# A change to a kernel

A Trainium2 kernel in raw Bass. Each change is traced through the code before it is run; then its result is given, and at the end why.

## The inputs

From the reference program:

~~~python
kernel_name = 'mk_xattn_ffn_d4_seqx_r8_039bb1'
~~~

The reference program's inputs, by name, type and shape:

~~~text
x: float32 [32, 128, 128]
ctx_768: float32 [32, 77, 96]
mask_BxS2_bk0: bool [32, 77]
L0_xattn_q_w: float32 [128, 128]
L0_xattn_q_b: float32 [128]
L0_xattn_kv_w: float32 [96, 256]
L0_xattn_kv_b: float32 [256]
L0_xattn_proj_w: float32 [128, 128]
L0_xattn_proj_b: float32 [128]
L0_ffn_gamma: float32 [128]
L0_ffn_beta: float32 [128]
L0_ffn_Wg: float32 [8, 128]
L0_ffn_bg: float32 [8]
L0_ffn_W1: float32 [8, 512, 128]
L0_ffn_b1: float32 [8, 512]
L0_ffn_W2: float32 [8, 128, 512]
L0_ffn_b2: float32 [8, 128]
L1_xattn_Wq: float32 [128, 1024]
L1_xattn_Wk: float32 [96, 1024]
L1_xattn_Wv: float32 [96, 1024]
L1_xattn_Wo: float32 [1024, 128]
L1_xattn_bo: float32 [128]
L1_ffn_Wg: float32 [128, 24]
L1_ffn_W1: float32 [24, 128, 512]
L1_ffn_b1: float32 [24, 512]
L1_ffn_W2: float32 [24, 512, 128]
L1_ffn_b2: float32 [24, 128]
L1_ffn_ln_hid_w: float32 [4, 512]
L1_ffn_ln_hid_b: float32 [4, 512]
L1_ffn_ln_out_w: float32 [128]
L1_ffn_ln_out_b: float32 [128]
L2_xattn_ln_x_g: float32 [96]
L2_xattn_ln_x_b: float32 [96]
L2_xattn_ln_l_g: float32 [128]
L2_xattn_ln_l_b: float32 [128]
L2_xattn_qn_g: float32 [64]
L2_xattn_kn_g: float32 [64]
L2_xattn_Wq: float32 [128, 128]
L2_xattn_Wkv: float32 [256, 96]
L2_xattn_Wlkv: float32 [256, 128]
L2_xattn_Wo: float32 [128, 128]
L2_xattn_bo: float32 [128]
L2_ffn_router_w: float32 [8, 128]
L2_ffn_w1: float32 [8, 128, 512]
L2_ffn_w2: float32 [8, 512, 128]
L3_xattn_Wq: float32 [128, 512]
L3_xattn_Wk: float32 [96, 512]
L3_xattn_Wv: float32 [96, 512]
L3_xattn_Wo: float32 [512, 128]
L3_xattn_bo: float32 [128]
L3_ffn_Wq: float32 [128, 128]
L3_ffn_bq: float32 [128]
L3_ffn_Wk: float32 [128, 128]
L3_ffn_bk: float32 [128]
L3_ffn_Wv: float32 [128, 128]
L3_ffn_bv: float32 [128]
L3_ffn_Wo: float32 [128, 128]
L3_ffn_bo: float32 [128]
L3_ffn_gW: float32 [128, 8]
L3_ffn_gb: float32 [8]
L3_ffn_W1: float32 [8, 128, 256]
L3_ffn_b1: float32 [8, 256]
L3_ffn_W2: float32 [8, 256, 128]
L3_ffn_b2: float32 [8, 128]
L3_ffn_ln1_g: float32 [128]
L3_ffn_ln1_b: float32 [128]
L3_ffn_ln2_g: float32 [128]
L3_ffn_ln2_b: float32 [128]
~~~

## The kernel

This version passes the check below. Parts that the changes do not touch are left out, as marked.

~~~python
from contextlib import ExitStack
import numpy as np
import concourse.bass as bass
from concourse import mybir
F32 = mybir.dt.float32
U8 = mybir.dt.uint8
U32 = mybir.dt.uint32
ALU = mybir.AluOpType
ACT = mybir.ActivationFunctionType
AX_X = mybir.AxisListType.X
P = 128
NBATCH = 32
NTURN = NBATCH // 4
NKEY = 77
CTX = 96
# ... lines 16 to 18 left out
        self.eng, self.sem, self.turn, self.length, self.count = eng, sem, turn, length, 0
# ... lines 20 to 25 left out
class Net:
    def __init__(self, nc, ctx):
        self.nc, self.ctx = nc, ctx
        self.semaphores = []
    def sb(self, name, shape, dt=F32):
        return self.ctx.enter_context(self.nc.sbuf_tensor(name, shape, dt))
    def sem(self, name):
        self.semaphores.append(self.nc.alloc_semaphore(name))
        return self.semaphores[-1]
# ... lines 35 to 39 left out
def wide_attention_stage(nc, net, spec, w, pre, kept, ready, early, post=None):
    name, heads, hd = spec["name"], spec["heads"], 64
    scale = float(hd) ** -0.5
    inner, NK, U = heads * hd, NKEY, 8
    NC, HU = inner // P, heads // U
    NU, TU = NBATCH * HU, 4 * HU
    VAR = HU
    singly = HU > 1
    with ExitStack() as ctx:
        def sb(n, shape, dt=F32):
            return ctx.enter_context(nc.sbuf_tensor(f"{name}_{n}", shape, dt))
        def sem(n):
            return net.sem(f"{name}_{n}")
# ... lines 53 to 55 left out
        wqT, wkT, wv, wo, bo = (w[k] for k in ("wqT", "wkT", "wv", "wo", "bo"))
        context = net.context
        a = sb("a", [CTX, heads, P]) if ready < NTURN else None
# ... lines 59 to 62 left out
        keys = [early.keys, sb("keys1", [P, heads, 4, NK])]
        vals = [early.vals, sb("vals1", [NK, 4, inner])]
        soft = [sb(f"soft{i}", [P, U, NK]) for i in range(4)]
# ... lines 66 to 68 left out
        probsT = [sb(f"probsT{i}", [NK, U, P]) for i in range(2)]
# ... lines 70 to 80 left out
        fetched = [sem(f"fetched{i}") for i in range(2)]
        chain, products_ps, a_ready = sem("chain"), sem("products_ps"), sem("a_ready")
        var_ready, rstd_ready, normed, biased = sem("var_ready"), sem("rstd_ready"), sem("normed"), sem("biased")
        job_ps, keys_out, act_out = sem("job_ps"), sem("keys_out"), sem("act_out")
        scores_ready, max_ready, shifted = sem("scores_ready"), sem("max_ready"), sem("shifted")
# ... lines 86 to 107 stand in the diff
        def outs_by(job):
# ... lines 109 to 114 stand in the diff
            dve.wait_ge(combined, b + 1)
            link = Link(dve, first_chain, b, 2)
            link(dve.bn_stats(stats[:, b, :], x[:, b, :]))
            link(dve.bn_aggr(mean_var[:, b, :], stats[:, b, :]))
            dve.tensor_scalar(rstd[:, b:b + 1], mean_var[:, b, 1:2], EPS, None, ALU.add).then_inc(first_var, 1)
# ... lines 120 to 129 left out
        def first_take(act, b):
            act.wait_ge(first_turned, b + 1)
            act.copy(xT[0][:, b * P:(b + 1) * P], first_bank[b][:, 0:P]).then_inc(first_tokens, 1)
# ... lines 133 to 153 left out
        def take_keys(dve, t, j):
            what, k = kind((t, j)), number[(t, j)]
            if what not in ("k", "l"):
                return
            dve.wait_ge(job_ps, k + 1)
            if what == "l":
# ... lines 160 to 166 stand in the diff
                dve.wait_ge(gathered[g % 8], (g // 8 + 1) * 2 * 16)
            else:
                dve.wait_ge(mixed, g + 1)
            dve.scalar_tensor_tensor(x[:, g, :], got[g % 8][k][:, :], pre["routed"].gate[:, k, g:g + 1],
                                     x[:, g, :], ALU.mult, ALU.add).then_inc(combined if k else mixed, 1)
        def combined_at(n):
            m = n // HU
            if n % HU:
# ... lines 175 to 177 left out
        def var_at(n):
            if singly and n < TU:
                return 1 if n == 2 * HU else None
            return n // TU + 1 if n % TU == VAR and n // TU + 1 < NTURN else None
        def normalize_at(n):
            if singly and n < TU:
                return 1 if n == 2 * HU + 1 else None
            return n // TU + 1 if n % TU == VAR + HU and n // TU + 1 < NTURN else None
# ... lines 186 to 201 left out
        def pick(dve, picks, t, step):
# ... lines 203 to 206 left out
            if step == 0:
                dve.wait_ge(keys_out, outs_by((t, "l"))[0])
# ... lines 209 to 220 left out
        def maximum(dve, n):
            ps = score_ps[:, :, 0:4 * NK].rearrange("p r (j k) -> p r j k", j=4)
            dve.wait_ge(scores_ready, n + 1)
            dve.tensor_reduce(mx[n % 2][:, :].rearrange("p (r j) -> p r j", r=2), ps, AX_X, ALU.max).then_inc(max_ready, 1)
        def shift(dve, n):
            ps = score_ps[:, :, 0:4 * NK].rearrange("p r (j k) -> p r j k", j=4)
            dve.wait_ge(max_ready, n + 1)
            top = mx[n % 2][:, :].rearrange("p (r j) -> p r j", r=2).unsqueeze(3).to_broadcast([P, 2, 4, NK])
# ... lines 229 to 241 left out
        def take_others(act, t, j):
            what, k = kind((t, j)), number[(t, j)]
            if what in ("k", "l"):
                return
            act.wait_ge(job_ps, k + 1)
            bank = prep_bank[k % 2]
# ... lines 248 to 261 stand in the diff
            act.activation(flat, flat, ACT.Exp, scale=scale).then_inc(exp_done, 1)
        def rest_exponents(act, t):
            act.wait_ge(less_top, t + 1)
            act.activation(rest[:, :, :], rest[:, :, :], ACT.Exp).then_inc(rest_done, 1)
        def take_turned(act, n, i):
            act.wait_ge(turned, 2 * n + i + 1)
            act.copy(probsT[n % 2][:, 4 * i:4 * i + 4, :],
                     turn_bank[i][0:NK, :].rearrange("p (m t) -> p m t", m=4)).then_inc(turned_out, 1)
        def take_attention(act, n):
            act.wait_ge(values_done, n + 1)
            act.copy(attnT[n % 2][:, :, :], out_bank[:, :].rearrange("p (c t) -> p c t", c=4)).then_inc(attnT_ready, 1)
# ... lines 273 to 275 left out
        def add_bias(pool, t):
            after_normalize(pool, t)
            to = x[:, 4 * t:4 * t + 4, :]
            pool.tensor_tensor(to, to, bo[:, :].unsqueeze(1).to_broadcast([P, 4, P]), ALU.add).then_inc(biased, 1)
# ... lines 280 to 289 left out
        def weigh(pool, n):
            pool.wait_ge(inv_ready, n + 1)
            tile = soft[n % 4][:, :, :]
            pool.tensor_tensor(tile, tile, rinv[n % 2][:, :].unsqueeze(2).to_broadcast([P, U, NK]),
                               ALU.mult).then_inc(probs_ready, 1)
        def do_job(pe, t, j):
            what, k = kind((t, j)), number[(t, j)]
            if k >= 2:
                by_dve, by_act = outs_by(order[k - 2])
                pe.wait_ge(keys_out, by_dve) if kind(order[k - 2]) in ("k", "l") else pe.wait_ge(act_out, by_act)
            bank = prep_bank[k % 2]
            if what == "t":
# ... lines 302 to 304 left out
                last.then_inc(job_ps, 1)
                return
            if what == "l":
                pe.wait_ge(act_out, outs_by((t, "t"))[1])
                for b in range(4):
# ... lines 310 to 316 stand in the diff
                    last = pe.transpose(bank[:, b * P:(b + 1) * P], xn[t % 2][:, b, :], ident[:, :])
# ... lines 318 to 325 stand in the diff
            t, b = g // 4, g % 4
            pe.wait_ge(shifted, n)
            if t == 0 and u == 0:
                pe.wait_ge(first_tokens, b + 1)
# ... lines 330 to 336 stand in the diff
                last = pe.matmul(score_ps[:, i, 0:4 * NK], xT[t % 2][:, b * P:(b + 1) * P],
                                 keys[t % 2][:, U * u + 4 * i:U * u + 4 * i + 4, b, :], start=True, stop=True)
            last.then_inc(scores_ready, 1)
        def turn_unit(pe, n, i):
            if i == 0:
# ... lines 342 to 346 left out
            for m in range(4):
                last = pe.transpose(turn_bank[i][0:NK, m * P:(m + 1) * P], soft[n % 4][:, 4 * i + m, :], ident[:, :])
            last.then_inc(turned, 1)
        def values(pe, n):
            g, u = n // HU, n % HU
            t, b = g // 4, g % 4
            pe.wait_ge(turned_out, 2 * n + 2)
# ... lines 354 to 361 stand in the diff
                                 vals[t % 2][:, b, h * 64:(h + 1) * 64], probsT[n % 2][:, m, :], start=True, stop=True)
            last.then_inc(values_done, 1)
        def project(pe, n):
            g, u = n // HU, n % HU
            pe.wait_ge(attnT_ready, n + 1)
            if u == 0:
                pe.wait_ge(added, g)
            for c in range(4):
                last = pe.matmul(proj_bank[:, 0:P], attnT[n % 2][:, c, :], wo[:, 4 * u + c, :],
                                 start=(u == 0 and c == 0), stop=(u == HU - 1 and c == 3))
            if u == HU - 1:
# ... lines 373 to 375 left out
        def _(sp):
            def fetch(t):
                if t >= 2:
                    sp.wait_ge(values_done, (t - 1) * TU)
                for u in range(HU):
                    sp.dma_start(keys[t % 2][:, U * u:U * u + U, :, :], kept["keys"][t, u, :, :, :, :]).then_inc(fetched[t % 2], 16)
                    sp.dma_start(vals[t % 2][:, :, 512 * u:512 * u + 512], kept["vals"][t, u, :, :, :]).then_inc(fetched[t % 2], 16)
            if post and post["fill"]:
                fill_zeros(net, None, sp)
            if ready > 1:
# ... lines 386 to 391 stand in the diff
            gather(pool, 1)
            if not singly:
                for g in range(2, 6):
                    gather(pool, g)
            for b in range(4):
# ... lines 397 to 404 left out
            for n in range(NU + TAIL):
                t, i = n // TU, n % TU
# ... lines 407 to 410 left out
                if post and n >= place_of(0) and (n - place_of(0)) % TU == 0:
                    invert_done(pool, (n - place_of(0)) // TU)
                if i == 2 * HU and t + 1 < NTURN:
                    add_bias(pool, t + 1)
                if n % HU == 0:
                    m = n // HU
# ... lines 417 to 421 left out
        def _(dve):
            picks = [Link(dve, pick_chain, t, 12) for t in range(NTURN)] if post else None
            for i in range(NC // 4 if ready < NTURN else 0):
                for odd in range(2):
                    dve.wait_ge(products_ps, NC // 4)
                    dve.tensor_copy(a[:, 8 * i + odd:8 * i + 8:2, :],
                                    net.banks[2 * i + odd][0:CTX, :].rearrange("p (h d) -> p h d", h=4)).then_inc(a_ready, 1)
# ... lines 429 to 439 left out
            for n in range(NU + TAIL):
                g, u = n // HU, n % HU
                t, i = n // TU, n % TU
# ... lines 443 to 463 left out
                if post and n >= place_of(0) and (n - place_of(0)) % TU == 0:
                    dve.wait_ge(added, 4 * ((n - place_of(0)) // TU + 1))
# ... lines 466 to 536 left out
def packed_attention_stage(nc, net, spec, w, later=None, first=None, behind=None):
    name, kind = spec["name"], spec["kind"]
    heads, hd = 16, 8
    scale = float(hd) ** -0.5
    own = kind == "self"
    NK, KD = (P, P) if own else (NKEY, CTX)
    with ExitStack() as ctx:
        def sb(n, shape, dt=F32):
            return ctx.enter_context(nc.sbuf_tensor(f"{name}_{n}", shape, dt))
        def sem(n):
            return net.sem(f"{name}_{n}")
# ... lines 548 to 552 left out
        wq, wk, wv, wo, bo, bq, bk, bv = (w[k] for k in ("wq", "wk", "wv", "wo", "bo", "bq", "bk", "bv"))
        diag, context = net.diag, net.context
# ... lines 555 to 559 left out
        vals = [sb(f"vals{i}", [NK, 4, heads, 32]) for i in range(2)]
# ... lines 561 to 579 left out
        turned, turned_out, values_done = sem("turned"), sem("turned_out"), sem("values_done")
# ... lines 581 to 614 left out
        def divide(dve, g):
            dve.wait_ge(values_done, g + 1)
# ... lines 617 to 624 left out
        def take_tokens(act, t):
            act.wait_ge(xT_ps, t + 1)
            act.copy(xT[:, :], prep_bank[:, :]).then_inc(xT_out, 1)
# ... lines 628 to 635 left out
        def take_queries(act, t):
            act.wait_ge(q_ps, t + 1)
            act.activation(qT[t % 2][:, :], prep_bank[:, :], ACT.Identity, bias=bq[:, 0:1]).then_inc(q_out, 1)
# ... lines 639 to 649 left out
        def take_turned(act, g, u):
            act.wait_ge(turned, g * 4 + u + 1)
            act.copy(probsT[g % 2][:, 4 * u:4 * u + 4, :],
                     turn_bank[u % 2][0:NK, :].rearrange("p (m t) -> p m t", m=4)).then_inc(turned_out, 1)
        def take_attention(act, g):
            act.wait_ge(values_done, g + 1)
            act.activation(attnT[:, :], out_bank[:, 0:P], ACT.Identity, bias=bv[:, 0:1]).then_inc(attnT_ready, 1)
# ... lines 657 to 659 left out
        def add_bias(pool, t):
# ... lines 661 to 666 left out
            pool.tensor_tensor(to, to, bo[:, :].unsqueeze(1).to_broadcast([P, 4, P]), ALU.add).then_inc(biased, 1)
# ... lines 668 to 684 left out
        def queries_job(pe, t):
            pe.wait_ge(k_out, t + 1)
            pe.matmul(prep_bank[:, :], wq[:, :], xT[:, :], start=True, stop=True).then_inc(q_ps, 1)
# ... lines 688 to 712 left out
        def values(pe, g):
# ... lines 714 to 730 left out
            last.then_inc(values_done, 1)
# ... lines 732 to 734 left out
        def project(pe, g):
            pe.wait_ge(attnT_ready, g + 1)
            pe.matmul(out_bank[:, P:2 * P], attnT[:, :], wo[:, 0, :], start=True, stop=True).then_inc(proj_done, 1)
        block = ctx.enter_context(nc.Block())
        if later:
# ... lines 740 to 743 left out
            def _(sp):
                def load_tokens(t):
                    sp.dma_start(x[:, 4 * t:4 * t + 4, :], first["x"][:, 4 * t:4 * t + 4, :]).then_inc(x_loaded[t], 16)
# ... lines 747 to 758 left out
        def _(pool):
            pool.memset(vals[0][:, :, :, :], 0.0).then_inc(zeroed, 1)
# ... lines 761 to 768 left out
            if first:
                pool.wait_ge(first_loaded, 16 * len(first["loads"]))
            add_bias(pool, 0)
            pool.memset(vals[1][:, :, :, :], 0.0).then_inc(zeroed, 1)
# ... lines 773 to 786 left out
        def _(dve):
            variances(dve, 0)
            if first:
                dve.wait_ge(first_loaded, 16 * len(first["loads"]))
            dve.tensor_scalar(bk_diag[:, :], diag[:, :], bk[:, 0:1], None, ALU.mult).then_inc(bias_masked, 1)
            if own:
                dve.wait_ge(bias_ps, 1)
                dve.tensor_tensor(bo[:, :], bo[:, :], out_bank[:, P:2 * P], ALU.add).then_inc(bias_ready, 1)
# ... lines 795 to 858 left out
        def _(pe):
            if first:
                pe.wait_ge(first_loaded, 16 * len(first["loads"]))
# ... lines 862 to 901 left out
class Early:
    def __init__(self, nc, net, ctx, name, heads, kept):
        self.keys = ctx.enter_context(nc.sbuf_tensor(f"{name}_keys0", [P, heads, 4, NKEY], F32))
        self.vals = ctx.enter_context(nc.sbuf_tensor(f"{name}_vals0", [NKEY, 4, 64 * heads], F32))
        self.net, self.name, self.kept, self.units = net, name, kept, heads // 8
    def fetch(self, sp):
        self.fetched = self.net.sem(f"{self.name}_fetched_early")
        for u in range(self.units):
            sp.dma_start(self.keys[:, 8 * u:8 * u + 8, :, :], self.kept["keys"][0, u, :, :, :, :]).then_inc(self.fetched, 16)
            sp.dma_start(self.vals[:, :, 512 * u:512 * u + 512], self.kept["vals"][0, u, :, :, :]).then_inc(self.fetched, 16)
    def end(self, sp):
        sp.wait_ge(self.fetched, 32 * self.units)
class Latent:
    def __init__(self, nc, net, ctx, t):
        def sb(n, shape, dt=F32):
            return ctx.enter_context(nc.sbuf_tensor(f"L2_{n}", shape, dt))
        self.keys = sb("keys", [P, NBATCH, NKEY + P])
# ... lines 919 to 921 left out
        self.wo = sb("wo", [P, P]); self.bo = sb("bo", [P, P])
# ... lines 923 to 931 left out
class ContextKeys:
    def __init__(self, nc, net, ctx, latent, t):
        def sb(n, shape, dt=F32):
            return ctx.enter_context(nc.sbuf_tensor(f"L2c_{n}", shape, dt))
        def sem(n):
            return net.sem(f"L2c_{n}")
# ... lines 938 to 1023 left out
    def act(self, act, e):
# ... lines 1025 to 1043 left out
        if j is not None:
            if j >= 2:
                act.wait_ge(self.summed, j - 1)
            for i, bank in enumerate((self.pair_bank, self.turn_bank)):
                ps = bank[0:NKEY, :].rearrange("p (b f) -> p b f", b=2)
                act.wait_ge(self.pair_ready, 2 * j + i + 1)
                act.copy(latent.values[:, 4 * j + 2 * i:4 * j + 2 * i + 2, :], ps[:, :, P:2 * P]).then_inc(self.v_out, 1)
# ... lines 1051 to 1088 left out
def latent_stage(nc, net, latent, before, behind):
    heads, NK, R = 2, NKEY + P, 4
    with ExitStack() as ctx:
        def sb(n, shape, dt=F32):
            return ctx.enter_context(nc.sbuf_tensor(f"L2x_{n}", shape, dt))
        def sem(n):
            return net.sem(f"L2x_{n}")
        x, ident = net.x, net.ident
        keys, wqkv = latent.keys, latent.wqkv
# ... lines 1098 to 1120 left out
        job_ps, keys_out, act_out = sem("job_ps"), sem("keys_out"), sem("act_out")
# ... lines 1122 to 1125 left out
        turned, turned_out, values_done = sem("turned"), sem("turned_out"), sem("values_done")
# ... lines 1127 to 1131 left out
        def jobs_at(n, place):
            t, i = n // 4, n % 4
            found = [(t + lag, j) for j, (lag, *at) in places.items() if at == [i, place] and 0 <= t + lag < NTURN]
# ... lines 1135 to 1140 left out
        def by_dve(job):
            return job[1] in ("k", "l")
        def outs_by(job):
            some = [by_dve(j) for j in order[:number[job] + 1]]
            return sum(some), len(some) - sum(some)
# ... lines 1146 to 1221 left out
        def take_job(dve, job):
            if not by_dve(job):
                return
            t, what = job
# ... lines 1226 to 1249 left out
        def maximum(dve, n):
            dve.wait_ge(scores_ready, n + 1)
            dve.tensor_reduce(mx[n % 2][:, :], score_ps[:, :, 0:NK], AX_X, ALU.max).then_inc(max_ready, 1)
# ... lines 1253 to 1265 left out
        def take_others(act, job):
            if by_dve(job):
                return
            t, what = job
# ... lines 1270 to 1272 left out
            if what == "t":
                act.copy(lT[:, :], bank[:, :]).then_inc(act_out, 1)
            elif what == "x":
                act.activation(xT[:, :], bank[:, :], ACT.Identity, scale=latent.lat_g[:, 0:1],
                               bias=latent.lat_b[:, 0:1]).then_inc(act_out, 1)
            elif what == "q":
                act.copy(qT[t % 2][:, :], bank[:, :]).then_inc(act_out, 1)
            else:
                b = int(what[1])
                if t >= R and b == 0:
                    act.wait_ge(values_done, 4 * (t - R + 1))
                act.copy(raw[t % R][:, b, :], bank[:, 0:3 * P]).then_inc(act_out, 1)
                if b == 3:
                    act.wait_ge(act_out, outs_by(job)[1])
# ... lines 1287 to 1307 left out
        def take_turned(act, n):
# ... lines 1309 to 1311 left out
            act.copy(probs_ctx[n % 2][:, :, :], ps[0:NKEY, 2:4, :]).then_inc(turned_out, 1)
        def take_attention(act, n):
            act.wait_ge(values_done, n + 1)
            act.copy(attnT[n % 2][:, :], out_bank[:, 0:P]).then_inc(attnT_ready, 1)
# ... lines 1316 to 1333 left out
        def add_bias(pool, t):
            pool.wait_ge(normed, t + 1)
            to = x[:, 4 * t:4 * t + 4, :]
            pool.tensor_tensor(to, to, latent.bo[:, :].unsqueeze(1).to_broadcast([P, 4, P]), ALU.add).then_inc(biased, 1)
# ... lines 1338 to 1340 left out
        def do_job(pe, job):
            t, what = job
            k = number[job]
            if k >= 2:
                dve_outs, act_outs = outs_by(order[k - 2])
                pe.wait_ge(keys_out, dve_outs) if by_dve(order[k - 2]) else pe.wait_ge(act_out, act_outs)
# ... lines 1347 to 1351 left out
            elif what == "l":
                pe.wait_ge(act_out, outs_by((t, "t"))[1])
# ... lines 1354 to 1365 left out
            else:
                b = int(what[1])
                if b == 0:
                    pe.wait_ge(act_out, outs_by((t, "x"))[1])
                last = pe.matmul(bank[:, 0:3 * P], xT[:, b * P:(b + 1) * P], wqkv[:, :], start=True, stop=True)
            last.then_inc(job_ps, 1)
        def scores(pe, n):
            t, b = n // 4, n % 4
            pe.wait_ge(shifted, n)
            if b == 0:
                pe.wait_ge(keys_out, outs_by((t, "k"))[0])
                pe.wait_ge(act_out, outs_by((t, "q"))[1])
# ... lines 1378 to 1392 left out
        def values(pe, n):
# ... lines 1394 to 1401 left out
            last.then_inc(values_done, 1)
        def project(pe, n):
            pe.wait_ge(attnT_ready, n + 1)
            pe.wait_ge(added, n)
            pe.matmul(proj_bank[:, 0:P], attnT[n % 2][:, :], latent.wo[:, :], start=True, stop=True).then_inc(proj_done, 1)
# ... lines 1407 to 1493 left out
def best(dve, link, net, scores, n, experts, top, hot, least):
    shape = [P, n, experts]
    index = net.index64[:, 0:experts].unsqueeze(1).to_broadcast(shape)
# ... lines 1497 to 1503 left out
    link(dve.scalar_tensor_tensor(tiles["left"], tiles["hot"][0], -3e38, logits, ALU.mult, ALU.add))
    best(dve, link, net, tiles["left"], n, experts, tiles["top"][1], tiles["hot"][1], tiles["least"])
TOP_TWO_LINKS = 11
class Final:
    def __init__(self, nc, ctx, t):
        def sb(n, shape):
            return ctx.enter_context(nc.sbuf_tensor(f"L3f_{n}", shape, F32))
# ... lines 1511 to 1540 left out
def final_moe_stage(nc, net, final, out_dram, ctx):
    E, FC = 8, 2
    NU = NTURN * E
    parts = [(0, 1), (1, 2), (2, 4), (4, 8)]
    part_of = [next(q for q, (lo, hi) in enumerate(parts) if lo <= e < hi) for e in range(E)]
    def sb(n, shape, dt=F32):
        return ctx.enter_context(nc.sbuf_tensor(f"L3f_{n}", shape, dt))
    def sem(n):
        return net.sem(f"L3f_{n}")
# ... lines 1550 to 1559 left out
                 hot=[sb(f"hot{i}", [P, 4, E])[:, :, :] for i in range(2)], left=sb("left", [P, 4, E])[:, :, :])
# ... lines 1561 to 1618 left out
        to, shape = base[t % 3][:, :, :], [P, 4, P]
# ... lines 1620 to 1631 left out
    def take_gates(act, t):
# ... lines 1633 to 1636 left out
        act.copy(gatesT[t % 2][:, :], gate_bank[0:E, :]).then_inc(gatesT_ready, 1)
# ... lines 1638 to 1643 left out
        bank = turn_bank if t else gate_bank
# ... lines 1645 to 1670 left out
    def run(ctx):
        def sb(n, shape, dt=F32):
            return ctx.enter_context(nc.sbuf_tensor(f"L3f_{n}", shape, dt))
# ... lines 1674 to 1731 left out
        def take_sum(act, t):
# ... lines 1733 to 1735 left out
            act.copy(yT[:, :], y_bank[t % 2][:, :]).then_inc(yT_ready, 1)
# ... lines 1737 to 1858 left out
class Routed:
    def __init__(self, nc, ctx, name, tiles, xn=None, wide=0):
        def sb(n, shape, dt=F32):
            return ctx.enter_context(nc.sbuf_tensor(f"{name}_{n}", shape, dt))
# ... lines 1863 to 1871 left out
class Chosen:
    def __init__(self, nc, ctx, name, experts):
        def sb(n, shape):
            return ctx.enter_context(nc.sbuf_tensor(f"{name}_{n}", shape, F32))
# ... lines 1876 to 1878 left out
class KeysAhead:
    def __init__(self, nc, net, ctx, name, w, heads, kept, banks, pieces, sets=2):
        def sb(n, shape, dt=F32):
            return ctx.enter_context(nc.sbuf_tensor(f"{name}_{n}", shape, dt))
        def sem(n):
            return net.sem(f"{name}_{n}")
# ... lines 1885 to 1887 left out
        self.keys = [sb(f"keys{i}", [P, 8, 4, NKEY]) for i in range(sets)]
        self.vals = [sb(f"vals{i}", [NKEY, 4, 512]) for i in range(sets)]
# ... lines 1890 to 1901 left out
    def act_products(self, act):
        for i in range(self.rounds):
            act.wait_ge(self.products_ps, i + 1)
            for odd in range(2):
                act.copy(self.a[:, 8 * i + odd:8 * i + 8:2, :],
                         self.banks[odd][0:CTX, :].rearrange("p (h d) -> p h d", h=4)).then_inc(self.a_out, 1)
# ... lines 1908 to 1923 left out
    def act_piece(self, act, k, jobs):
        if k >= self.sets and 0 in jobs:
            act.wait_ge(self.stored[k % self.sets], 32 * (k // self.sets))
        for j in jobs:
# ... lines 1928 to 1933 left out
            else:
                act.copy(self.vals[k % self.sets][:, j - 8, :], bank[0:NKEY, :]).then_inc(self.out, 1)
    def sp_piece(self, sp, k):
        t, u = self.pieces[k]
        sp.wait_ge(self.out, 12 * (k + 1))
        sp.dma_start(self.kept["keys"][t, u, :, :, :, :], self.keys[k % self.sets][:, :, :, :]).then_inc(self.stored[k % self.sets], 16)
        sp.dma_start(self.kept["vals"][t, u, :, :, :], self.vals[k % self.sets][:, :, :]).then_inc(self.stored[k % self.sets], 16)
# ... lines 1941 to 1943 left out
def route(nc, net, name, E, capacity, routed, logits, beside=None, first=0, lead=0, chosen=None):
    grouped, wide = capacity is not None, routed.wide
    whole_sum = grouped or wide
    with ExitStack() as ctx:
        def sb(n, shape, dt=F32):
            return ctx.enter_context(nc.sbuf_tensor(f"{name}r_{n}", shape, dt))
        def sem(n):
            return net.sem(f"{name}r_{n}")
        B, W = NBATCH, E * NBATCH
# ... lines 1953 to 1955 left out
        left = sb("left", [P, E, B]); count = [sb(f"count{i}", [P, E, B]) for i in range(2)]
# ... lines 1957 to 1971 left out
        found, high_ready, low_ready, tokens_ps, kept = (
            sem("found"), sem("high_ready"), sem("low_ready"), sem("tokens_ps"), sem("kept"))
# ... lines 1974 to 1995 left out
        def _(act):
# ... lines 1997 to 2010 left out
            for b in range(B):
                if b % BC == 0:
                    act.wait_ge(found, b // BC + 1)
# ... lines 2014 to 2016 left out
        def _(dve):
# ... lines 2018 to 2108 left out
            for c in range(CHUNKS):
                bs = slice(c * BC, (c + 1) * BC)
                dve.tensor_tensor(high[:, bs, :, :], net.iota[:, 0:H].unsqueeze(1).unsqueeze(1).to_broadcast([P, BC, 2, H]),
                                  tile_f[:, bs, :].unsqueeze(3).to_broadcast([P, BC, 2, H]),
                                  ALU.is_equal).then_inc(found, 1)
# ... lines 2114 to 2168 left out
def chunk_experts(nc, net, w1_dram, w2_dram, routed, rows_dram, early):
    E, FC, N = 8, 4, 4
    with ExitStack() as ctx:
        def sb(n, shape, dt=F32):
            return ctx.enter_context(nc.sbuf_tensor(f"L2e_{n}", shape, dt))
        def sem(n):
            return net.sem(f"L2e_{n}")
# ... lines 2176 to 2276 left out
def norm_and_logits(nc, net, t, routed, logits):
    E = 8
    with ExitStack() as ctx:
        def sb(n, shape, dt=F32):
            return ctx.enter_context(nc.sbuf_tensor(f"L0n_{n}", shape, dt))
        def sem(n):
            return net.sem(f"L0n_{n}")
# ... lines 2284 to 2385 left out
def gated_experts(nc, net, w1_dram, w2_dram, gain, routed, rows_dram, early):
    FC, Q, N, R = 4, 2, 6, 4
    T = TILES_0
    with ExitStack() as ctx:
        def sb(n, shape, dt=F32):
            return ctx.enter_context(nc.sbuf_tensor(f"L0e_{n}", shape, dt))
        def sem(n):
            return net.sem(f"L0e_{n}")
# ... lines 2394 to 2497 left out
def hidden_experts(nc, net, w1_dram, b1_dram, routed, rows_dram, latent, t):
    E, FF, Q, N, H = 24, 512, 3, 4, 4
    with ExitStack() as ctx:
        def sb(n, shape, dt=F32):
            return ctx.enter_context(nc.sbuf_tensor(f"L1h_{n}", shape, dt))
        def sem(n):
            return net.sem(f"L1h_{n}")
# ... lines 2505 to 2539 left out
        def _(act):
            for e in range(E):
# ... lines 2542 to 2544 left out
                act.copy(xT[e % 2][:, :], turn_bank[e % 2][:, 0:Q * P]).then_inc(xT_ready, 1)
# ... lines 2546 to 2581 left out
def mix_hidden(nc, net, gain_dram, offset_dram, routed, rows_dram, mixed_dram, beside):
    FF, G, M, W = 512, 7, 6, 4
    NP = NBATCH // 2
    with ExitStack() as ctx:
        def sb(n, shape, dt=F32):
            return ctx.enter_context(nc.sbuf_tensor(f"L1m_{n}", shape, dt))
        def sem(n):
            return net.sem(f"L1m_{n}")
# ... lines 2590 to 2704 left out
def output_experts(nc, net, w2_dram, b2_dram, mixed_dram, routed, rows_dram):
    E, FF, Q, FC, N = 24, 512, 3, 4, 3
    with ExitStack() as ctx:
        def sb(n, shape, dt=F32):
            return ctx.enter_context(nc.sbuf_tensor(f"L1o_{n}", shape, dt))
        def sem(n):
            return net.sem(f"L1o_{n}")
# ... lines 2712 to 2800 left out
def build(nc, t, out, stages):
    with ExitStack() as ctx:
# ... lines 2803 to 2812 left out
        ahead = ctx.enter_context(ExitStack())
        def keep(layer, names, shapes, within=ahead):
            tiles = {k: within.enter_context(nc.sbuf_tensor(f"{layer}_{k}", shape, F32)) for k, shape in shapes.items()}
            return tiles, [(tile, t[names[k]]) for k, tile in tiles.items()]
        def packed_shapes(depth):
            return dict(wk=[depth, P], wq=[P, P], wv=[depth, P], wo=[P, 1, P], bo=[P, P], bq=[P, 1], bk=[P, 1], bv=[P, 1])
        def wide_shapes(chunks):
            return dict(wqT=[P, chunks, P], wkT=[P, chunks, CTX], wv=[CTX, chunks * P], wo=[P, chunks, P], bo=[P, P])
        net.iota = net.sb("iota", [P, P]); net.ids = net.sb("ids", [P, NBATCH])
        ws, laters = keep("L3s", {k: "L3s_" + k for k in packed_shapes(P)}, packed_shapes(P), ctx)
        net.context = ahead.enter_context(nc.sbuf_tensor("context", [CTX, NBATCH, NKEY], F32))
# ... lines 2824 to 2833 stand in the diff
        net.mixed1 = nc.dram_tensor("mixed1", (NBATCH * P, 512), F32).ap()
        net.rows1 = nc.dram_tensor("rows1", (SLOTS_1 + 1, P), F32).ap()
        kept1, kept3 = (dict(keys=nc.dram_tensor(f"{n}_keys", (NTURN, units, P, 8, 4, NKEY), F32).ap(),
                             vals=nc.dram_tensor(f"{n}_vals", (NTURN, units, NKEY, 4, 512), F32).ap())
                        for n, units in (("L1", 2), ("L3", 1)))
        net.rows0 = nc.dram_tensor("rows0", (SLOTS_0, P), F32).ap()
        net.rows2 = nc.dram_tensor("rows2", (SLOTS_2, P), F32).ap()
        first = [(net.ident, t["ident"]), (net.diag, t["diag"])] + first + [(net.context, t["ctxT"])]
        later.append((net.index64, t["index64"]))
        with nc.Block() as block:
            @block.vector
            def _(dve):
                dve.memset(net.ones_row[:, :], 1.0)
                dve.memset(net.minus_half[:, :], -0.5)
# ... lines 2848 to 2853 stand in the diff
                logits0 = inner.enter_context(nc.sbuf_tensor("L0f_logits", [P, 8, NBATCH], F32))
                norm_and_logits(nc, net, t, routed0, logits0)
                route(nc, net, "L0f", 8, None, routed0, logits0,
                      dict(w=w1, heads=16, kept=kept1, pieces=[(t, u) for t in range(READY_1) for u in range(2)]), 1, 3)
            with ExitStack() as upto:
                logits = upto.enter_context(nc.sbuf_tensor("L1f_logits", [P, 24, NBATCH], F32))
                chosen = Chosen(nc, upto, "L1f", 24)
                with ExitStack() as within:
# ... lines 2862 to 2866 left out
                    wide_attention_stage(nc, net, spec("L1x", 16), w1,
                                         pre=dict(routed=routed0, rows=net.rows0, n_rows=SLOTS_0),
                                         post=dict(E=24, wg=gate1["wg"], routed=routed, logits=logits, chosen=chosen, fill=True),
                                         kept=kept1, ready=READY_1, early=early)
                route(nc, net, "L1f", 24, 86, routed, logits,
                      dict(w=w3, heads=8, kept=kept3, pieces=[(t, 0) for t in range(2)]), 1, 12, chosen)
            passing.close()
            routed2 = Routed(nc, part, "L2f", SLOTS_2 // P, routed.xn)
            logits2 = part.enter_context(nc.sbuf_tensor("L2f_logits", [P, 8, NBATCH], F32))
            with ExitStack() as inner:
                latent = Latent(nc, net, inner, t)
                capacity_moe_stage(nc, net, routed, latent,
                                   dict(w=w3, heads=8, kept=kept3, pieces=[(t, 0) for t in range(2, 4)]))
                net.release_semaphores()
                latent_stage(nc, net, latent, dict(routed=routed, rows=net.rows1, n_rows=SLOTS_1 + 1),
                             dict(E=8, routed=routed2, logits=logits2))
            early = Early(nc, net, part, "L3x", 8, kept3)
            chunked_moe_stage(nc, net, routed2, logits2,
                              dict(w=w3, heads=8, kept=kept3, pieces=[(t, 0) for t in range(4, READY_3)]), early)
            net.release_semaphores()
            wide_attention_stage(nc, net, spec("L3x", 8), w3,
                                 pre=dict(routed=routed2, rows=net.rows2, n_rows=SLOTS_2),
                                 kept=kept3, ready=READY_3, early=early)
        ahead.close()
        if "L3f" in stages:
            with ExitStack() as part:
# ... lines 2893 to 2905 left out
def layouts(i):
    a = {"x": i["x"].transpose(1, 0, 2), "ctxT": i["ctx_768"].transpose(2, 0, 1)}
    a["L0_xattn_q_w"] = i["L0_xattn_q_w"]
    a["L0k"], a["L0v"] = i["L0_xattn_kv_w"][:, :P], i["L0_xattn_kv_w"][:, P:]
# ... lines 2910 to 2913 left out
    for n, key in (("L1", "L1o"), ("L3", "L3o")):
# ... lines 2915 to 2918 left out
        wo = i[f"{n}_xattn_Wo"]
# ... lines 2920 to 2970 left out
~~~

## The check

Each version is built for the chip and then run in the instruction-level simulator with its race detector on. The run must end, and the outputs must be finite and agree with the reference within bounds. A version can fail by a data race, a semaphore race, a deadlock, NaN or inf, wrong values, a read of memory that it has not written, or a refusal by the build. The simulator fills memory that was never written with NaN and refuses most reads of bytes that still belong to an earlier tile.

## Change 1, to the kernel above

~~~diff
--- before.py
+++ after.py
@@ -86,22 +86,38 @@
         exp_done, sum_ready, inv_ready, probs_ready = sem("exp_done"), sem("sum_ready"), sem("inv_ready"), sem("probs_ready")
         turned, turned_out, values_done = sem("turned"), sem("turned_out"), sem("values_done")
         attnT_ready, proj_done, added = sem("attnT_ready"), sem("proj_done"), sem("added")
-        jobs = [("k", h) for h in range(heads)] + [("x", 0)] + [("v", i) for i in range(4 * HU)]
-        J = len(jobs)
+        ROWS = 4 * NK
+        flat_tiles = [range(ROWS * t // P if t == ready else -(-ROWS * t // P), -(-ROWS * (t + 1) // P)) for t in range(NTURN)]
+        values_of = [[("v", (f, c)) for f in flat_tiles[t] for c in range(HU)] for t in range(NTURN)]
+        def mingled(t):
+            found, left = [], list(values_of[t])
+            for h in range(heads):
+                found.append(("k", h))
+                if h % 2 and len(left) > 2:
+                    found.append(left.pop(0))
+            found += left
+            found.insert(2 * len(found) // 3, ("x", 0))
+            return found
+        jobs_of = [mingled(t) for t in range(NTURN)]
+        tokens_at = [jobs_of[t].index(("x", 0)) for t in range(NTURN)]
+        scores_after = [max(tokens_at[t], jobs_of[t].index(("k", heads - 1))) for t in range(NTURN)]
+        value_jobs = [job for t in range(ready, NTURN) for job in values_of[t]]
+        value_number = {job[1]: k for k, job in enumerate(value_jobs)}
         def place_of(t):
             return TU * (t + 1) + 2
         def jobs_at(n, place):
             t, i = n // TU, 3 * (n % TU) + place
             found = []
             if t + 1 < NTURN and t + 1 < ready:
-                found = [(t + 1, heads)] if i == 9 * HU else []
+                found = [(t + 1, tokens_at[t + 1])] if i == 9 * HU else []
             elif t + 1 < NTURN:
+                J = len(jobs_of[t + 1])
                 found = [(t + 1, j) for j in range(J * i // (3 * TU), J * (i + 1) // (3 * TU))]
             if post and place == 1:
                 found += [(d, what) for d in range(NTURN) for what, late in (("t", 2), ("l", 3)) if n == place_of(d) + late]
             return found
         def kind(job):
-            return job[1] if job[1] in ("t", "l") else jobs[job[1]][0]
+            return job[1] if job[1] in ("t", "l") else jobs_of[job[0]][job[1]][0]
         TAIL = 10 if post else 3
         order = [job for n in range(NU + TAIL) for place in range(3) for job in jobs_at(n, place)]
         number = {job: k for k, job in enumerate(order)}
@@ -109,6 +125,13 @@
             some = [kind(j) in ("k", "l") for j in order[:number[job] + 1]]
             return sum(some), len(some) - sum(some)
         first_bank = [turn_bank[0], turn_bank[1], out_bank, proj_bank]
+        S = 2
+        staged = [sb(f"staged{i}", [P, 512]) for i in range(S)]
+        v_stored, v_fetched = [sem(f"v_stored{i}") for i in range(S)], [sem(f"v_fetched{i}") for i in range(2)]
+        flat_context = context[:, :, :].rearrange("p b k -> p (b k)")
+        flat_values = nc.dram_tensor(f"{name}_flat_values", (HU, NBATCH * NK, 512), F32).ap()
+        def rows_of(f):
+            return min(P, NBATCH * NK - P * f)
         def first_variances(dve, b):
             for k in range(2):
                 combine(dve, b, k)
@@ -160,7 +183,7 @@
                 dve.tensor_copy(post["logits"][:, :, 4 * t:4 * t + 4],
                                 prep_bank[k % 2][:, 0:4 * E].rearrange("p (b e) -> p e b", b=4)).then_inc(keys_out, 1)
                 return
-            dve.tensor_copy(keys[t % 2][:, jobs[j][1], :, :],
+            dve.tensor_copy(keys[t % 2][:, jobs_of[t][j][1], :, :],
                             prep_bank[k % 2][:, 0:4 * NK].rearrange("p (b k) -> p b k", b=4)).then_inc(keys_out, 1)
         def combine(dve, g, k):
             if k == 0:
@@ -248,14 +271,14 @@
             if what == "t":
                 act.copy(lT[:, :], bank[:, :]).then_inc(act_out, 1)
                 return
-            i = jobs[j][1]
             if what == "x":
                 act.copy(xT[t % 2][:, :], bank[:, :]).then_inc(act_out, 1)
                 return
-            b, c = i // HU, i % HU * 512
-            if t >= 2:
-                act.wait_ge(values_done, (t - 1) * TU)
-            act.copy(vals[t % 2][:, b, c:c + 512], bank[0:NK, :]).then_inc(act_out, 1)
+            i = value_number[jobs_of[t][j][1]]
+            m = rows_of(jobs_of[t][j][1][0])
+            if i >= S:
+                act.wait_ge(v_stored[i % S], 16 * (i // S))
+            act.copy(staged[i % S][0:m, :], bank[0:m, :]).then_inc(act_out, 1)
         def exponents(act, n):
             flat = soft[n % 4][:, :, :].rearrange("p h k -> p (h k)")
             act.wait_ge(shifted, n + 1)
@@ -310,7 +333,7 @@
                     last = pe.matmul(bank[:, b * E:(b + 1) * E], lT[:, b * P:(b + 1) * P], wg[:, :], start=True, stop=True)
                 last.then_inc(job_ps, 1)
                 return
-            i = jobs[j][1]
+            i = jobs_of[t][j][1]
             if what == "x":
                 pe.wait_ge(normed, t)
                 for b in range(4):
@@ -318,8 +341,10 @@
             elif what == "k":
                 last = pe.matmul(bank[:, 0:4 * NK], a[:, i, :], context[:, 4 * t:4 * t + 4, :], start=True, stop=True)
             else:
-                b, c = i // HU, i % HU * 512
-                last = pe.matmul(bank[0:NK, :], context[:, 4 * t + b, :], wv[:, c:c + 512], start=True, stop=True)
+                f, c = i
+                m = rows_of(f)
+                last = pe.matmul(bank[0:m, :], flat_context[:, P * f:P * f + m], wv[:, 512 * c:512 * c + 512],
+                                 start=True, stop=True)
             last.then_inc(job_ps, 1)
         def scores(pe, n):
             g, u = n // HU, n % HU
@@ -330,7 +355,7 @@
             if t and b == 0:
                 if t < ready:
                     pe.wait_ge(fetched[t % 2], 32 * HU * ((t + 1) // 2))
-                by_dve, by_act = outs_by((t, heads))
+                by_dve, by_act = outs_by((t, tokens_at[t] if t < ready else scores_after[t]))
                 pe.wait_ge(keys_out, by_dve)
                 pe.wait_ge(act_out, by_act)
             for i in range(2):
@@ -354,8 +379,8 @@
             pe.wait_ge(attnT_ready, n)
             if n == 0:
                 pe.wait_ge(first_tokens, 4)
-            if b == 0 and u == 0 and t >= ready:
-                pe.wait_ge(act_out, outs_by((t, J - 1))[1])
+            if b == 0 and t >= ready:
+                pe.wait_ge(v_fetched[t % 2], 16 * (HU * ((t - ready) // 2) + u + 1))
             for m in range(U):
                 h = U * u + m
                 last = pe.matmul(out_bank[64 * (m % 2):64 * (m % 2) + 64, m // 2 * P:(m // 2 + 1) * P],
@@ -386,6 +411,22 @@
                 sp.wait_ge(scores_ready, 1)
             for t in range(1, ready):
                 fetch(t)
+            for t in range(ready, NTURN):
+                for j, (what, job) in enumerate(jobs_of[t]):
+                    if what != "v":
+                        continue
+                    f, c = job
+                    k = value_number[job]
+                    sp.wait_ge(act_out, outs_by((t, j))[1])
+                    sp.dma_start(flat_values[c, P * f:P * f + rows_of(f), :], staged[k % S][0:rows_of(f), :]).then_inc(v_stored[k % S], 16)
+                for i in range(S):
+                    sp.wait_ge(v_stored[i], 16 * len(range(i, k + 1, S)))
+                if t >= 2:
+                    sp.wait_ge(values_done, (t - 1) * TU)
+                for u in range(HU):
+                    sp.dma_start(vals[t % 2][:, :, 512 * u:512 * u + 512],
+                                 flat_values[u, ROWS * t:ROWS * (t + 1), :].rearrange("(b k) d -> k b d", k=NK)
+                                 ).then_inc(v_fetched[t % 2], 16)
         @block.gpsimd
         def _(pool):
             gather(pool, 0)
@@ -2824,10 +2865,11 @@
         w3, later3 = keep("L3x", dict(wqT="L3qT", wkT="L3kT", wv="L3_xattn_Wv", wo="L3o", bo="L3_xattn_bo"), wide_shapes(4))
         routed = Routed(nc, ahead, "L1f", SLOTS_1 // P)
         passing = ctx.enter_context(ExitStack())
-        w0, first = keep("L0x", dict(wq="L0_xattn_q_w", wk="L0k", wv="L0v", wo="L0o", bo="L0_xattn_proj_b",
-                                     bq="L0_xattn_q_b", bk="L0kb", bv="L0vb"), packed_shapes(CTX), passing)
         w1, later1 = keep("L1x", dict(wqT="L1qT", wkT="L1kT", wv="L1_xattn_Wv", wo="L1o", bo="L1_xattn_bo"), wide_shapes(8), passing)
         gate1, laterg = keep("L1f", dict(wg="L1f_wg"), dict(wg=[P, 24]), passing)
+        starting = ctx.enter_context(ExitStack())
+        w0, first = keep("L0x", dict(wq="L0_xattn_q_w", wk="L0k", wv="L0v", wo="L0o", bo="L0_xattn_proj_b",
+                                     bq="L0_xattn_q_b", bk="L0kb", bv="L0vb"), packed_shapes(CTX), starting)
         later = later1 + laterg + later3 + laters + [(net.iota, t["iota"]), (net.ids, t["token_ids"])]
         net.xn_rows = nc.dram_tensor("xn_rows", (NBATCH * P, P), F32).ap()
         net.hidden1 = nc.dram_tensor("hidden1", (SLOTS_1 + 1, 512), F32).ap()
@@ -2848,6 +2890,7 @@
         def spec(layer, heads, kind="cross"):
             return dict(name=layer, heads=heads, kind=kind)
         packed_attention_stage(nc, net, spec("L0x", 16), w0, later=later, first=dict(x=t["x"], loads=first))
+        starting.close()
         with ExitStack() as part:
             routed0 = Routed(nc, passing, "L0f", 2 * TILES_0, routed.xn, TILES_0)
             with ExitStack() as inner:
~~~

### Trace

1. Hunks in order.
- Job list: `jobs` becomes `jobs_of[t]`, value jobs become `(f, c)` flat tiles, and `tokens_at`, `scores_after` and `value_number` are new.
- `jobs_at` and `kind` index by turn.
- New `staged` (2 × [128,512] fp32), `v_stored` (2), `v_fetched` (2), a `flat_context` view and DRAM `flat_values`.
- `take_keys` uses a new index.
- `take_others`: value jobs copy into `staged` instead of `vals`.
- `do_job`: the value matmul takes `flat_context` columns and writes `bank[0:m, :]`.
- `scores`: job index of the `keys_out`/`act_out` waits.
- `values`: the `act_out` wait becomes a `v_fetched` wait.
- SP: stores of `staged`, then fetches into `vals`.
- `build`: `w0` moves to `starting`, closed after the packed stage.

2. Tiles. ROWS = 4·77 = 308. The starts 308t/128 round up to 0, 3, 5, 8, 10, 13, 15, 17, 20 for t = 0 to 8. Turn t takes `range(ceil(start), ceil(end))`, except that turn `ready` starts at the floor. For example, with ready = 3, turn 3 takes tiles 7 to 9, and turn 4 takes 10 to 12 while its rows 1232 to 1279 lie in tile 9, stored in turn 3. Tile 19 has min(128, 2464 − 2432) = 32 rows. Every row of a fetched turn is therefore stored in that turn or an earlier one, starting at `ready`.

3. Operands. `lhsT` is `flat_context[:, P*f:P*f+m]`, [96, m], and `rhs` is `wv[:, 512*c:512*c+512]`, [96, 512]. The output is m × 512 fp32, one 2 KiB bank. The Act copy reads only rows 0 to m, which this matmul writes. The DMA destination `vals[:, :, 512u:...]` is [77, 4, 512], and the source `"(b k) d -> k b d"` gives [77, 4, 512]. Dim 0 is the partition on the SBUF side. Shapes and memories are legal.

4. Can `staged` be overwritten under its store? Copy i waits `v_stored[i % S]` at 16·(i//S). For i = 2 that is 16, reached when store 0 lands; for i = 5 it is 32 on semaphore 1, after stores 1 and 3. Store i is issued only after copy i (`sp.wait_ge(act_out, outs_by((t, j))[1])`), so at the wait no later store on that semaphore is in flight. One store per semaphore is outstanding, and the count is exact.

5. Does the fetch see stored rows? Before it, SP waits for `16 * len(range(i, k + 1, S))` on both semaphores, with k the last value job of the turn. If k = 5, each is 48: three stores each, the whole total. Act cannot cause a sixth store early, because SP itself issues stores in order. The DRAM read-after-write closes on these waits.

6. Is `vals[t % 2]` free? SP waits `values_done` at (t−1)·TU, which is every value unit up to turn t−2, the last reader of that slot. Write-after-read is ordered. The counted units read no `vals` later than turn t−2's, so SP does not wait on its own future there.

7. `scores`. For t < ready the index is `tokens_at[t]`, a job that `jobs_at` does place. For t ≥ ready it is the later of x and the last key, so `outs_by` covers all keys and the tokens. Value jobs placed before it only raise the Act count. Value jobs after it are guarded separately in `values`.

8. Position of x. For HU = 2, with 4 value jobs, J = 21 and x is at index 13: slot 15, which is unit 5 place 0. Formerly J = 25 and index 16 gave slot 16, unit 5 place 1. Normalization is scheduled at residue VAR + HU = 4 in later turns, so it precedes. For HU = 1, x moves to unit residue 2, place 0 or 1, beside normalization at residue 2. The loop bodies that fix the order inside a unit are left out, so a cycle can neither be shown nor excluded there.

9. `values` and `v_fetched`. SP issues, back to back with no wait between:
`for u in range(HU): sp.dma_start(vals[t % 2]...).then_inc(v_fetched[t % 2], 16)`.
The reader does `if b == 0 and t >= ready: pe.wait_ge(v_fetched[t % 2], 16 * (HU * ((t - ready) // 2) + u + 1))`. For L1x, HU = 16/8 = 2. At t = ready the wait for u = 0 is ≥ 16 and for u = 1 is ≥ 32. Both DMAs are in flight on one semaphore that totals 32. Is 16 proof that u = 0 landed?

10. The Trainium skill's DMA page says a DMA's 16 increments come from engines that finish independently, and that HWDGE posts 16 − k at once for k engines used. Here the outermost dim is 77 partitions, whose largest divisor up to 16 is 11, so k = 11. Each DMA therefore adds 5 at once. Two DMAs give 10 before any data, and any 6 engine completions out of 22, some from u = 1, reach 16. The page names exactly this: two in-flight DMAs on one semaphore can satisfy a wait meant for the first. Issue from the same SP queue does not help, since completion is not FIFO per issuing engine.

11. Does another wait close it? At b = 0, u = 0, PE also waits `turned_out`, `attnT_ready` and, for n == 0, `first_tokens`; none comes from these DMAs. The matmul then reads `vals[t % 2][:, b, h*64:...]` for h 0 to 7, the u = 0 half. The u = 1 wait at 32 is the whole total and is sound, but it comes later. By contrast, the printed `fetched` wait is `32 * HU * ...`, a whole total, `stored` is waited in steps of 32, and `gathered` in `2 * 16`. The partial wait is new. For L3x, HU = 1, so there is one DMA and no ambiguity.

12. Does L1x reach it? It needs READY_1 < 8; its value is not printed, but the in-stage job path and the `products_ps` loop over several `NC // 4` rounds exist for ready < NTURN.

13. Space. `staged` adds 4096 bytes per partition; `w0` returns five 512-byte tiles and three 4-byte columns, 2572 bytes, to the L1x stage. The total cannot be formed from the printed lines. `starting` is opened last and closed before `routed0` is made; the last user of `w0` is the packed stage, which has returned by then.

14. Weighing. The tile arithmetic, staging reuse and DRAM ordering hold. The partial `v_fetched` wait in L1x can be met by increments of either DMA, on every schedule that reaches turn `ready`. The unordered read of `vals` is its consequence, so the ambiguous wait should be reported first. The forecast is a semaphore race; what remains open is READY_1, the unit order near normalization, and space.

Verdict before the run: it fails with a semaphore race (chance of passing: 22 in 100).

### Result

The version failed with a semaphore race.

~~~text
SemaphoreRace: PE (I-9484) waits for semaphore $153 L1x_v_fetched1 >= 16, which can be met by SP (I-6381) (incremented it to 16) and also by SP (I-6382) (incremented it to 32): on hardware the wait may pass after either.
~~~

## Trying a fix

Steps 9 to 11 found this: PE I-9484 is the wait for `L1x_v_fetched1` >= 16, and SP I-6381 and I-6382 raise that semaphore to 16 and 32. The reader needs one wait for the whole total before its first read; no other printed wait takes a partial total.

~~~diff
--- before.py
+++ after.py
@@ -380,6 +380,6 @@
             if n == 0:
                 pe.wait_ge(first_tokens, 4)
-            if b == 0 and t >= ready:
-                pe.wait_ge(v_fetched[t % 2], 16 * (HU * ((t - ready) // 2) + u + 1))
+            if b == 0 and u == 0 and t >= ready:
+                pe.wait_ge(v_fetched[t % 2], 16 * HU * ((t - ready) // 2 + 1))
             for m in range(U):
                 h = U * u + m
~~~

The wait now counts every `v_fetched` increment so far, 32 per turn of a slot in L1x and 16 in L3x. The next fetch on that semaphore waits on `values_done` for all units of this turn, so its increments come after the wait. SP issues both halves without a wait between them, so no cycle is added. Space and semaphores are unchanged. The remaining risk is a hidden fault: the moved x job beside normalization in L3x, or another ordering in left-out lines. Chance of passing: 79 in 100.

The patched version passed the check.

The pass confirms the patched wait: it counts both loads before PE reads `vals`, which cures the fault. It was not run on a chip. It adds more order than needed: in L1x the `u` = 0 units also wait for the `u` = 1 half, so that overlap of load and matmul is given up. One `v_fetched` semaphore per slot and half, in its definition, the DMA and the wait, would keep it. L3x has one half and loses nothing.

## Why change 1 failed

For a wait for at least a count on a semaphore that DMAs raise, an increment that it did not count must be ordered after the wait or after the counted ones. The message shows a wait that has neither; the Trainium skill's DMA page agrees. Before the change, Act wrote these turns' `vals` and PE waited on `act_out` for the last job. A chip would be exposed: PE could read the `u` = 0 half before it has landed. That is not run.

The trace in hindsight. The forecast before the run was right. Steps 9 to 11 decided it, by the true cause.

Step 5 is false in "Act cannot cause a sixth store early": with k = 5 the waited total already holds six stores, so the excluded one is the seventh.

Step 8 is false in "place 0 or 1": for HU = 1, J = 11 puts x at index 6 and J = 12 at index 7, both in slot 7, place 1. Four tiles give J = 13 and slot 8, place 2. Place 0 does not occur. "Moves to unit residue 2" is false too: the former J = 13 had x at index 8, slot 8, already residue 2, place 2.

The failing result settles step 12: READY_1 is below 8. The pass of the patched version, which keeps everything else, answers step 8's cycle doubt and step 13's space doubt for the check. Both rested on left-out lines.

To carry over. When several DMAs raise one semaphore and a reader waits for a partial count, check that every increment the wait does not count is ordered after the wait or after the increments it counts. Where neither holds, the partial total does not say which DMA landed.
